# A change to a kernel

A Trainium2 kernel in raw Bass. Each change is traced through the code before it is run; then its result is given, and at the end why.

## The inputs

The reference program's inputs, by name, type and shape:

~~~text
L0_attn_x: float32 [4, 512, 128]
L0_attn_W_dq: float32 [64, 128]
L0_attn_W_uq: float32 [128, 64]
L0_attn_W_dkv: float32 [64, 128]
L0_attn_W_uk: float32 [128, 64]
L0_attn_W_uv: float32 [128, 64]
L0_attn_W_o: float32 [128, 128]
L0_ffn_router_w: float32 [128, 8]
L0_ffn_w0_kernel: float32 [8, 128, 688]
L0_ffn_w1_kernel: float32 [8, 128, 688]
L0_ffn_wo_kernel: float32 [8, 688, 128]
L1_attn_Wq: float32 [128, 128]
L1_attn_Wk: float32 [128, 128]
L1_attn_Wv: float32 [128, 128]
L1_attn_Wo: float32 [128, 128]
L1_attn_bo: float32 [128]
L1_ffn_Wr1: float32 [128, 32]
L1_ffn_br1: float32 [32]
L1_ffn_Wr2: float32 [32, 8]
L1_ffn_br2: float32 [8]
L1_ffn_Ws1: float32 [128, 512]
L1_ffn_bs1: float32 [512]
L1_ffn_Ws2: float32 [512, 128]
L1_ffn_bs2: float32 [128]
L1_ffn_We1: float32 [8, 128, 512]
L1_ffn_be1: float32 [8, 512]
L1_ffn_We2: float32 [8, 512, 128]
L1_ffn_be2: float32 [8, 128]
~~~

## The kernel

This version passes the check below. Parts that the changes do not touch are left out, as marked.

~~~python
from contextlib import ExitStack
import concourse.bass as bass
from concourse import mybir
F32 = mybir.dt.float32
F32R = mybir.dt.float32r
BF16 = mybir.dt.bfloat16
ALU = mybir.AluOpType
ACT = mybir.ActivationFunctionType
AX = mybir.AxisListType.X
P = 128
BATCH, SEQ, C = 4, 512, 128
TOK = BATCH * SEQ
TILES = TOK // P
QT = SEQ // P
BLOCKS = TOK // 512
EPS = 1e-5
G, E = 8, 8
GTOK = TOK // G
CAP = (int(2.0 * GTOK / E) + 3) // 4 * 4
HID0 = 688
HCH = -(-HID0 // P)
HP = 8 * -(-HID0 // (8 * HCH))
HSZ = [min(HP, HID0 - HP * c) for c in range(HCH)]
SLOTS = E * CAP
EP = SLOTS // P
HID1 = 512
ICH = HID1 // P
E1 = E + 1
RH = C // 4
NH = 16
HD = C // NH
KVL = 64
QUADS = NH // 4
UNITS = BATCH * QUADS
# ... lines 35 to 43 stand in the diff
CONST_AT = {}
CONST_N = 0
for _name, _n in CONST_PARTS:
    CONST_AT[_name] = (CONST_N, CONST_N + _n)
    CONST_N += _n
def constants():
    import numpy as np
    t = np.zeros((P, CONST_N), np.float32)
    def part(name):
        a, b = CONST_AT[name]
        return t[:, a:b]
    row = np.arange(P)[:, None]
    col = np.arange(P)[None, :]
    part("ident")[:] = row == col
    part("iota")[:] = np.arange(SLOTS)
    part("upper")[:] = row < col
    part("mask_qk")[:] = np.where(col > row, NEG, 0.0)
    part("mask_kq")[:] = np.where(row > col, NEG, 0.0)
    for e in range(E):
        part("sel")[e, e * P:(e + 1) * P] = 1.0
    part("rev")[:] = E - np.arange(E)
    part("slot0")[:] = CAP * np.arange(E)
    lane = np.arange(P) % 32
    part("q_lo")[:, 0] = np.where(lane // HD == 1, -1.0, 0.0)
    part("k_lo")[:, 0] = np.where(lane // HD == 2, -1.0, np.where((lane == MROW) | (lane == MROW + 1), 1.0, 0.0))
    part("k_one")[:, 0] = np.where((lane == MROW) | (lane == MROW + 1), 1.0, 0.0)
# ... lines 70 to 72 left out
        self.eng, self.sem, self.n, self.i, self.per = eng, sem, 0, None, 0
# ... lines 74 to 78 left out
        self.i, self.per, self.start = i, per, self.n
# ... lines 80 to 83 left out
def program(nc, a, const, out):
    ctx = ExitStack()
    with ctx:
# ... lines 87 to 90 left out
        def sems(phase, names):
            return {n: sem(f"{phase}_{n}") for n in names.split()}
        K = sb("consts", [P, CONST_N])
        def const_part(name):
            lo, hi = CONST_AT[name]
            return K[:, lo:hi]
        IDENT, IOTA, SEL = const_part("ident"), const_part("iota"), const_part("sel")
        REV, SLOT0 = const_part("rev"), const_part("slot0")
        Q_LO, K_LO, K_ONE = const_part("q_lo"), const_part("k_lo"), const_part("k_one")
        ident_b = sb("ident_b", [P, P], BF16)
        upper_b = sb("upper_b", [P, P], BF16)
        ones_b = sb("ones_b", [P, P], BF16)
        mask_qk_b = sb("mask_qk_b", [P, P], BF16)
        mask_kq_b = sb("mask_kq_b", [P, P], BF16)
        ones = sb("ones", [1, P])
        X = sb("X", [P, TILES, C])
        normed = sb("normed", [P, 2 * TOK])
        XN = normed[:, 0:TOK].rearrange("p (t c) -> p t c", t=TILES)
        XT = normed[:, TOK:2 * TOK]
# ... lines 110 to 117 left out
        lg, ex, raw, eq, key, m1, rest, m2, tmp8 = [te("r_" + n) for n in
                                                   "lg ex raw eq key m1 rest m2 tmp8".split()]
        m1_b, m1c_b, m2_b = te("r_m1b", BF16), te("r_m1cb", BF16), te("r_m2b", BF16)
        top, sm, rs, km, gate1, gate2, val1, val2, slot1, slot2 = [tt("t_" + n) for n in
                                                                   "top sm rs km gate1 gate2 val1 val2 slot1 slot2".split()]
        w1t, w2t, e2t, dent = [tt("t_" + n) for n in "w1 w2 e2 den".split()]
# ... lines 124 to 151 left out
        awk, at = {}, 0
        for n, rows, cols in (("dq", KVL, C), ("uq", C, KVL), ("dkv", KVL, C), ("uk", C, KVL), ("uv", C, KVL),
                              ("o", C, C), ("q1", C, C), ("k1", C, C), ("v1", C, C), ("o1", C, C),
                              ("uqT", KVL, C), ("woT0", C, C), ("mqT", C, C), ("keffT", KVL, C), ("veff", KVL, C), ("be1_rows", E1 * ICH, P)):
            awk[n] = wide_f[0:rows, at:at + cols]
            at += cols
        uqT, woT0, mqT, keffT, veff, be1_rows = [awk[n] for n in "uqT woT0 mqT keffT veff be1_rows".split()]
        wq_rep = sb("wq_rep", [P, NH, 4, HD])
        wk_rep = sb("wk_rep", [P, NH, 4, HD])
        wv = sb("wv", [C, C])
# ... lines 162 to 164 left out
        qs = [sb(f"qs{n}", [P, SEQ], F32R) for n in range(4)]
        ks = [sb(f"ks{n}", [P, SEQ], F32R) for n in range(4)]
        qk_hi = sb("qk_hi", [P, 2, SEQ], F32R)
        mx = sb("mx", [P, 2, QT, 4])
        nm = sb("nm", [4, 2, SEQ], F32R)
        vtok = XN
        va = [eo_f[:, 512 * n:512 * n + 512].rearrange("p (t r v) -> p t r v", t=QT, r=4) for n in range(4)]
        pt = wide_part(0, QT * 4 * SEQ).rearrange("p (s r q) -> p s r q", s=QT, r=4)
        osb = eo_f[:, 4 * 512:5 * 512]
        prod = wide_part(0, NH * NH * HD)
        pvp = wide_part(2, 2 * NH * HD * NH).rearrange("p (s x) -> p s x", s=2)
        ei_f = ei[:, :, :, :].rearrange("p e g c -> p (e g c)")
        o_all = ei_f[:, 0:TOK].rearrange("p (t c) -> p t c", t=TILES)
        o_rows = ei_f[:, TOK:2 * TOK].rearrange("p (t c) -> p t c", t=TILES)
        qk_t = eo_f[:, 0:4 * 2 * C].rearrange("p (s c) -> p s c", s=4)
        vT_t = eo_f[:, 1024:1024 + 4 * C].rearrange("p (s d h) -> p s d h", s=4, d=HD)
        sc_t = eo_f[:, 1536:1536 + 4 * NH * NH].rearrange("p (s q k) -> p s q k", s=4, q=NH)
        pr_t = eo_f[:, 2560:2560 + 4 * NH * NH].rearrange("p (s q k) -> p s q k", s=4, q=NH)
        hmax, hsum, hrec = [sb(n, [P, 4, NH]) for n in ("hmax", "hsum", "hrec")]
        pvs = sb("pvs", [P, 2, NH, HD])
        heads_d = nc.dram_tensor("heads_d", (BATCH, NH, SEQ, HD), F32).ap()
        orec = sb("orec", [P, 16])
        otmp = sb("otmp", [P, 16, HD])
        pairs = [ctx.enter_context(nc.psum_tensor(f"banks{n}", [P, 2, 512], F32)) for n in range(4)]
        B = [pairs[n // 2][:, n % 2, :] for n in range(8)]
        x_in, const_in, aw_in, f0_in, f1_in, consts_up, zeros_up, x_out = [
            sem(n) for n in "x_in const_in aw_in f0_in f1_in consts_up zeros_up x_out".split()]
        vec_self, act_self, pool_self = sem("vec_self"), sem("act_self"), sem("pool_self")
        x_done = sem("x_done")
        prep_ps, prep_sb = sem("prep_ps"), sem("prep_sb")
        ln = sems("ln", "var std xn xt_ps xt")
        F0 = ("logits shifted ex m1 p1 m1c p2 gates disp disp_ps ei w_up0 w_up1 up gelu hid down eo cmb "
              "eot_ps eot ct_ps ct out out_free")
        F1 = "ones_row h1_ps h1 logits shifted ex dlt e2 wpad wt_ps wt wb_ps wb up silu hw down osb out out_free"
        AT = ("v_ps v va a_full a_hi a_free qk mx_ps mx nm_hi nm nm_dma st exp pv os heads")
        MX = "qkv_ps qkv sub ex pv_free pv o o_out rows ot_ps ot out_ps"
        PH = [sems("f0a", F0), sems("at0", AT), sems("f0b", F0),
# ... lines 202 to 207 stand in the diff
                eng.wait_ge(s["nm"], u + 1)
                for part in range(2):
                    eng.dma_start(qs[j][MROW + part:MROW + part + 97:32, :].bitcast(F32), nm[:, part, :].bitcast(F32))\
                       .then_inc(s["nm_dma"], 16)
        @block.sync
        def _(sp):
            sp.dma_start(K[:, :], const).then_inc(const_in, 16)
            xv = a["L0_attn_x"].rearrange("b (t p) c -> p (b t) c", p=P)
            for q in range(4):
                sp.dma_start(X[:, 4 * q:4 * q + 4, :], xv[:, 4 * q:4 * q + 4, :]).then_inc(x_in, 16)
            sp.dma_start(rw[:, :], a["L0_ffn_router_w"]).then_inc(f0_in, 16)
            def load_expert(s, n, e):
                e = bass.ds(e, 1)
                sp.dma_start(w0_s[n][:, :], a["L0_ffn_w0_kernel"][e, :, :].rearrange("e m h -> m (e h)"))\
                  .then_inc(s[f"w_up{n}"], 16)
                sp.dma_start(w1_s[n][:, :], a["L0_ffn_w1_kernel"][e, :, :].rearrange("e m h -> m (e h)"))\
                  .then_inc(s[f"w_up{n}"], 16)
                wo = a["L0_ffn_wo_kernel"][e, :, :].rearrange("e h m -> (e h) m")
                sp.dma_start(wo_s[n][0:HP, 0:HCH - 1, :], wo[0:HP * (HCH - 1), :].rearrange("(c p) m -> p c m", p=HP))\
                  .then_inc(s[f"w_up{n}"], 16)
                sp.dma_start(wo_s[n][0:HSZ[-1], HCH - 1, :], wo[HP * (HCH - 1):HID0, :]).then_inc(s[f"w_up{n}"], 16)
            def experts(s):
                for n in range(2):
                    load_expert(s, n, n)
                with sp.Fori(0, E // 2 - 1) as i:
# ... lines 233 to 235 left out
            def maxima(s):
                nm_dmas(sp, s, [(0, 0), (1, 1)])
                with sp.Fori(0, 3) as i:
                    nm_dmas(sp, s, [(4 * i + 2 + n, (2 + n) % 4) for n in range(4)])
                nm_dmas(sp, s, [(14, 2), (15, 3)])
            def mixing(s):
                with sp.Fori(0, BATCH) as i:
                    for n in range(4):
                        sp.wait_ge(s["o"], 4 * i + n + 1)
                        sp.dma_start(heads_d[bass.ds(i, 1), :, P * n:P * n + P, :].rearrange("b h p d -> p (b h) d"),
                                     o_all[:, bass.ds(4 * i + n, 1), :].rearrange("p t (h d) -> p (t h) d", h=NH))\
                          .then_inc(s["o_out"], 16)
                    sp.wait_ge(s["o_out"], 64 * i + 64)
                    rows = heads_d[bass.ds(i, 1), :, :, :].rearrange("b h s d -> (b h s d)")
                    sp.dma_start(o_rows[:, bass.ds(4 * i, 4), :], rows.rearrange("(t p c) -> p t c", p=P, c=C))\
                      .then_inc(s["rows"], 16)
            experts(PH[0])
            maxima(PH[1])
# ... lines 254 to 262 left out
        def _(pool):
# ... lines 264 to 270 left out
            def combine_rows(s):
                pool.wait_ge(s["gates"], 1)
                for t in range(TILES):
                    for n, (sl, gate) in enumerate(((slot1, gate1), (slot2, gate2))):
                        ins = pool.tensor_scalar(cmb_tmp[:, n, :], IOTA, sl[:, t:t + 1], gate[:, t:t + 1],
                                                 ALU.is_equal, ALU.mult)
                    ch.step(ins)
                    ins = pool.tensor_tensor(wide[:, t, :], cmb_tmp[:, 0, :], cmb_tmp[:, 1, :], ALU.add)
                    ins.then_inc(s["cmb"], 1)
                    pool.wait_ge(s["cmb"], t + 1)
            def values(s):
                def fill(b, j):
                    pool.tensor_copy(va[j][:, :, :, 0:HD],
                                     vtok[:, bass.ds(4 * b, 4), 4 * HD * j:4 * HD * (j + 1)]
# ... lines 285 to 289 left out
                for j in range(4):
                    pool.memset(va[j][:, :, :, HD:HD + 1], 1.0)
# ... lines 292 to 297 left out
            def mixing(s):
                def weigh(u, j):
                    pool.wait_ge(s["ex"], u + 1)
                    p4 = pr_t[:, j, :, :].unsqueeze(2).to_broadcast([P, NH, HD, NH])
                    v4 = vT_t[:, j, :, :].unsqueeze(1).to_broadcast([P, NH, HD, NH])
                    pool.tensor_tensor(pvp[:, j % 2, :].rearrange("p (q d k) -> p q d k", q=NH, d=HD), p4, v4, ALU.mult)\
# ... lines 304 to 313 left out
            def bias_row(s):
                pool.wait_ge(ln["xt"], BLOCKS * s["half"] + 1)
# ... lines 316 to 323 left out
        def _(act):
# ... lines 325 to 343 left out
            def norm(s):
                act.wait_ge(ln["var"], s["half"] + 1)
                act.activation(std[:, :], std[:, :], ACT.Sqrt).then_inc(ln["std"], 1)
                for q in range(4):
                    act.wait_ge(ln["xt_ps"], BLOCKS * s["half"] + q + 1)
                    act.activation(XT[:, 512 * q:512 * q + 512], B[q % 2], ACT.Copy).then_inc(ln["xt"], 1)
            def mixture0(s):
# ... lines 351 to 353 left out
                for g in range(G):
                    act.wait_ge(s["disp_ps"], g + 1)
                    act.activation(ei[:, :, g, :], B[5 + g % 2].rearrange("p (e c) -> p e c", e=E), ACT.Copy)\
                       .then_inc(s["ei"], 1)
                act.sem_inc(s["eo"], 1)
                with act.Fori(0, E // 2) as i:
                    for n in range(2):
# ... lines 361 to 368 left out
                        act.activation(eo[:, :, bass.ds(2 * i + n, 1), :].rearrange("p g e c -> p g (e c)"),
                                       B[4].rearrange("p (g c) -> p g c", g=G), ACT.Copy).then_inc(s["eo"], 1)
                for g in range(G):
                    act.wait_ge(s["eot_ps"], g + 1)
                    act.activation(ei[:, g, :, :].rearrange("p a b -> p (a b)"), B[g % 2], ACT.Copy)\
                       .then_inc(s["eot"], 1)
            def mixture1(s):
                norm(s)
                act.wait_ge(f1_in, 16 * (E + 9))
                for q in range(BLOCKS):
                    act.wait_ge(s["h1_ps"], q + 1)
                    act.activation(h1[0:RH, 512 * q:512 * q + 512], B[2 + q % 2][0:RH, :], ACT.Relu,
                                   bias=br1c[:, 0:1]).then_inc(s["h1"], 1)
                act.wait_ge(s["shifted"], 1)
                act.activation(ex[:, :, :], lg[:, :, :], ACT.Exp).then_inc(s["ex"], 1)
                act.wait_ge(s["dlt"], 1)
                act.activation(e2t[:, :], e2t[:, :], ACT.Exp, scale=0.5).then_inc(s["e2"], 1)
                for q in range(BLOCKS):
                    act.wait_ge(s["wt_ps"], q + 1)
                    act.activation(wT[:, 512 * q:512 * q + 512], B[q % 2][0:VW, :], ACT.Copy).then_inc(s["wt"], 1)
                with act.Fori(0, BLOCKS) as i:
                    for e in range(E1):
                        if e < E:
                            act.wait_ge(s["wb_ps"], E * i + e + 1)
                            act.activation(wb[:, e % 2, :], B[4 + e % 2], ACT.Copy).then_inc(s["wb"], 1)
                        for c in range(ICH):
                            act.wait_ge(s["up"], E1 * ICH * i + ICH * e + c + 1)
                            act.activation(hs[:, e % 2, c, :], B[c], ACT.Silu, bias=be1c[:, e, c:c + 1])\
# ... lines 397 to 409 stand in the diff
                        act.wait_ge(s["nm_dma"], 32 * u)
                    act.activation(nm[:, 0, :], B[6][0:4, :], ACT.Identity, scale=-1.0).then_inc(s["nm_hi"], 1)
                def step(u, j, base, do):
                    n = base
                    for x in range(8):
                        kt, rp = x // 2, x % 2
                        q0 = P * kt
                        act.wait_ge(s["st"], 8 * u + x + 1)
                        act.activation(pt[:, kt, 2 * rp:2 * rp + 2, q0:SEQ], pairs[1 + rp][:, :, q0:SEQ],
                                       ACT.Exp, scale=SCALE).then_inc(s["exp"], 1)
                        if x in (0, 4) and "a" in do:
                            hi(n, x // 4)
                            n += 1
                        if x == 1 and "o" in do:
                            act.wait_ge(s["pv"], u)
                            act.activation(osb, B[7], ACT.Copy).then_inc(s["os"], 1)
# ... lines 426 to 435 stand in the diff
                        step(4 * i + 1 + n, (1 + n) % 4, 10 + 16 * i + 4 * n, "amo")
                step(13, 1, 58, "mo")
                step(14, 2, 60, "mo")
                step(15, 3, 62, "o")
                act.wait_ge(s["pv"], UNITS)
                act.activation(osb, B[7], ACT.Copy).then_inc(s["os"], 1)
            def mixing(s):
                norm(s)
                def evacuate(u, j):
                    act.wait_ge(s["qkv_ps"], u + 1)
                    if not (isinstance(u, int) and u < 4):
                        act.wait_ge(s["pv"], u - 3)
                        act.wait_ge(s["sub"], u - 3)
                    act.activation(qk_t[:, j, :], B[2 + j % 2][:, 0:2 * C], ACT.Copy)
                    act.activation(vT_t[:, j, :, :].rearrange("p d h -> p h d"),
                                   B[2 + j % 2][:, 2 * C:3 * C].rearrange("p (h d) -> p h d", h=NH), ACT.Copy)\
                       .then_inc(s["qkv"], 1)
                def exponentials(u, j):
                    act.wait_ge(s["sub"], u + 1)
                    act.activation(pr_t[:, j, :, :], sc_t[:, j, :, :], ACT.Exp, scale=SCALE).then_inc(s["ex"], 1)
                for u in range(4):
                    evacuate(u, u)
                exponentials(0, 0)
                with act.Fori(0, 3) as i:
                    for n in range(4):
# ... lines 461 to 464 left out
                for q in range(4):
                    act.wait_ge(s["ot_ps"], q + 1)
                    act.activation(XT[:, 512 * q:512 * q + 512], B[q % 2], ACT.Copy).then_inc(s["ot"], 1)
# ... lines 468 to 474 left out
        def _(dve):
            ch = Chain(dve, vec_self)
            def bc(col, n=E):
                return col.unsqueeze(2).to_broadcast([P, TILES, n])
            def bce(row):
                return row.unsqueeze(1).to_broadcast([P, TILES, E])
            dve.wait_ge(const_in, 16)
            dve.tensor_copy(ident_b[:, :], IDENT)
            dve.tensor_copy(upper_b[:, :], const_part("upper"))
            dve.tensor_copy(mask_qk_b[:, :], const_part("mask_qk"))
            dve.tensor_copy(mask_kq_b[:, :], const_part("mask_kq")).then_inc(consts_up, 1)
            def prep():
                dve.wait_ge(zeros_up, 1)
                k = 0
                def take(dst, rows, cols):
                    nonlocal k
                    dve.wait_ge(prep_ps, k + 1)
                    dve.tensor_copy(dst, B[k % 2][0:rows, 0:cols]).then_inc(prep_sb, 1)
                    k += 1
                def rep(dst):
                    nonlocal k
                    dve.wait_ge(prep_ps, k + 1)
                    for cp in range(3):
                        ins = dve.tensor_copy(dst[:, :, cp, :], B[k % 2][:, 0:C].rearrange("p (h d) -> p h d", h=NH))
# ... lines 499 to 507 left out
                take(wv[:, :], C, C)
# ... lines 509 to 512 left out
            def norm(s):
# ... lines 514 to 519 left out
                dve.tensor_scalar(std[:, :], mv[:, :, 1], EPS, None, ALU.add).then_inc(ln["var"], 1)
                dve.wait_ge(ln["std"], s["half"] + 1)
                ch.step(dve.reciprocal(rstd[:, :], std[:, :]))
                for t in range(TILES):
                    dve.tensor_scalar(XN[:, t, :], X[:, t, :], mv[:, t, 0:1], rstd[:, t:t + 1], ALU.subtract, ALU.mult)\
                       .then_inc(ln["xn"], 1)
            def softmax(s):
                dve.wait_ge(s["logits"], 1)
                lps = B[2][:, 0:TILES * E].rearrange("p (t e) -> p t e", e=E)
                ch.step(dve.tensor_reduce(top[:, :], lps, AX, ALU.max))
                dve.tensor_tensor(lg[:, :, :], lps, bc(top[:, :]), ALU.subtract).then_inc(s["shifted"], 1)
                dve.wait_ge(s["ex"], 1)
                ch.step(dve.tensor_reduce(sm[:, :], ex[:, :, :], AX, ALU.add))
                ch.step(dve.reciprocal(rs[:, :], sm[:, :]))
                ch.step(dve.tensor_tensor(raw[:, :, :], ex[:, :, :], bc(rs[:, :]), ALU.mult))
            def first_max(src, gate, one_hot):
                ch.step(dve.tensor_reduce(gate[:, :], src[:, :, :], AX, ALU.max))
                ch.step(dve.tensor_tensor(eq[:, :, :], src[:, :, :], bc(gate[:, :]), ALU.is_equal))
                ch.step(dve.tensor_tensor(key[:, :, :], eq[:, :, :], bce(REV), ALU.mult))
                ch.step(dve.tensor_reduce(km[:, :], key[:, :, :], AX, ALU.max))
                ch.step(dve.tensor_tensor(one_hot[:, :, :], key[:, :, :], bc(km[:, :]), ALU.is_equal))
            def slots(ps, one_hot, val, slot):
                ch.step(dve.tensor_scalar(eq[:, :, :], ps, float(CAP), None, ALU.is_lt))
                ch.step(dve.tensor_tensor(one_hot[:, :, :], one_hot[:, :, :], eq[:, :, :], ALU.mult))
                ch.step(dve.tensor_tensor(tmp8[:, :, :], ps, bce(SLOT0), ALU.add))
                ch.step(dve.tensor_tensor(tmp8[:, :, :], tmp8[:, :, :], one_hot[:, :, :], ALU.mult))
                ch.step(dve.tensor_reduce(slot[:, :], tmp8[:, :, :], AX, ALU.add))
                ch.step(dve.tensor_reduce(val[:, :], one_hot[:, :, :], AX, ALU.add))
                ch.step(dve.scalar_tensor_tensor(slot[:, :], slot[:, :], -1.0, val[:, :], ALU.add, ALU.add))
            def mixture0(s):
# ... lines 550 to 552 left out
                ch.step(dve.tensor_tensor(tmp8[:, :, :], raw[:, :, :], m1[:, :, :], ALU.mult))
# ... lines 554 to 560 left out
                dve.tensor_tensor(gate1[:, :], gate1[:, :], val1[:, :], ALU.mult).then_inc(s["hid"], 2)
# ... lines 562 to 564 left out
                dve.tensor_tensor(gate2[:, :], gate2[:, :], val2[:, :], ALU.mult).then_inc(s["gates"], 1)
                for t in range(TILES):
# ... lines 567 to 571 left out
                    dve.scalar_tensor_tensor(dsp[:, d, :], IOTA, slot2[:, t:t + 1], dsp[:, d, :], ALU.is_equal, ALU.add)\
                       .then_inc(s["disp"], 1)
                with dve.Fori(0, E // 2) as i:
                    for n in range(2):
                        for c in range(HCH):
                            m = HSZ[c]
                            dve.wait_ge(s["gelu"], 2 * HCH * i + HCH * n + c + 1)
                            dve.tensor_tensor(hid[0:m, c, :], gel[0:m, c % 2, :], B[2 + c % 2][0:m, :], ALU.mult)\
# ... lines 580 to 586 left out
            def add_half(s, q, ps):
                dve.wait_ge(s["out"], q + 1)
                xq = X[:, 4 * q:4 * q + 4, :].rearrange("p t c -> p (t c)")
                ins = dve.scalar_tensor_tensor(xq, ps, 0.5, xq, ALU.mult, ALU.add)
                ins.then_inc(s["out_free"], 1)
                dve.wait_ge(s["out_free"], q + 1)
            def mixture1(s, last):
# ... lines 594 to 596 left out
                ch.step(dve.scalar_tensor_tensor(rest[:, :, :], m1[:, :, :], -2.0, raw[:, :, :], ALU.mult, ALU.add))
                first_max(rest, gate2, m2)
                dve.tensor_tensor(e2t[:, :], gate2[:, :], gate1[:, :], ALU.subtract).then_inc(s["dlt"], 1)
                dve.wait_ge(s["e2"], 1)
                ch.step(dve.tensor_scalar(dent[:, :], e2t[:, :], 1.0, None, ALU.add))
                ch.step(dve.reciprocal(w1t[:, :], dent[:, :]))
                ch.step(dve.tensor_tensor(w2t[:, :], w1t[:, :], e2t[:, :], ALU.mult))
                ch.step(dve.tensor_tensor(m1[:, :, :], m1[:, :, :], bc(w1t[:, :]), ALU.mult))
                ch.step(dve.tensor_tensor(m2[:, :, :], m2[:, :, :], bc(w2t[:, :]), ALU.mult))
                dve.tensor_tensor(wpad[:, :, 0:E], m1[:, :, :], m2[:, :, :], ALU.add).then_inc(s["wpad"], 1)
                with dve.Fori(0, BLOCKS) as i:
                    for e in range(E):
                        dve.wait_ge(s["wb"], E * i + e + 1)
                        for c in range(ICH):
                            dve.wait_ge(s["silu"], E1 * ICH * i + ICH * e + c + 1)
                            dve.tensor_tensor(hs[:, e % 2, c, :], hs[:, e % 2, c, :], wb[:, e % 2, :], ALU.mult)\
                               .then_inc(s["hw"], 1)
                    dve.wait_ge(s["down"], i + 1)
                    dve.tensor_copy(osb1, B[6]).then_inc(s["osb"], 1)
                    dve.wait_ge(s["out"], i + 1)
                    xq = X[:, bass.ds(4 * i, 4), :].rearrange("p t c -> p (t c)")
                    dve.scalar_tensor_tensor(xq, B[7], 0.5, xq, ALU.mult, ALU.add).then_inc(
                        x_done if last else s["out_free"], 1)
                if not last:
                    dve.wait_ge(s["out_free"], BLOCKS)
            def attention(s):
                norm(s)
                def split(n, u, j, k):
# ... lines 625 to 631 stand in the diff
                    dve.scalar_tensor_tensor(nm[:, 1, :], B[6][0:4, :], -1.0, nm[:, 0, :].bitcast(F32),
# ... lines 633 to 683 stand in the diff
                    for n in range(4):
                        step(4 * i + 1 + n, i + (1 + n) // 4, (1 + n) % 4, 10 + 16 * i + 4 * n, "abmo")
                    ch.end(3)
# ... lines 687 to 693 stand in the diff
                    dve.wait_ge(s["qkv"], u + 1)
                    q4 = qk_t[:, j, 0:C].rearrange("p (q d) -> p q d", q=NH).unsqueeze(2).to_broadcast([P, NH, NH, HD])
                    k4 = qk_t[:, j, C:2 * C].rearrange("p (k d) -> p k d", k=NH).unsqueeze(1).to_broadcast([P, NH, NH, HD])
                    p4 = prod.rearrange("p (q k d) -> p q k d", q=NH, k=NH)
                    ch.step(dve.tensor_tensor(p4, q4, k4, ALU.mult))
                    ch.step(dve.tensor_reduce(sc_t[:, j, :, :], p4, AX, ALU.add))
                    ch.step(dve.tensor_reduce(hmax[:, j, :], sc_t[:, j, :, :], AX, ALU.max))
                    m3 = hmax[:, j, :].unsqueeze(2).to_broadcast([P, NH, NH])
                    dve.tensor_tensor(sc_t[:, j, :, :], sc_t[:, j, :, :], m3, ALU.subtract).then_inc(s["sub"], 1)
                def sums(u, j):
                    dve.wait_ge(s["ex"], u + 1)
                    ch.step(dve.tensor_reduce(hsum[:, j, :], pr_t[:, j, :, :], AX, ALU.add))
                    ch.step(dve.reciprocal(hrec[:, j, :], hsum[:, j, :]))
                def outputs(u, j):
                    dve.wait_ge(s["pv"], u + 1)
                    p4 = pvp[:, j % 2, :].rearrange("p (q d k) -> p q d k", q=NH, d=HD)
                    dve.tensor_reduce(pvs[:, j % 2, :, :], p4, AX, ALU.add).then_inc(s["pv_free"], 1)
                    dve.wait_ge(s["pv_free"], u + 1)
                    r3 = hrec[:, j, :].unsqueeze(2).to_broadcast([P, NH, HD])
                    dve.tensor_tensor(o_all[:, bass.ds(u, 1), :].rearrange("p t (q d) -> p (t q) d", q=NH),
                                      pvs[:, j % 2, :, :], r3, ALU.mult).then_inc(s["o"], 1)
                scores(0, 0)
                scores(1, 1)
                sums(0, 0)
                with dve.Fori(0, 3) as i:
# ... lines 719 to 730 left out
                for q in range(4):
                    dve.wait_ge(s["out_ps"], q + 1)
                    xq = X[:, 4 * q:4 * q + 4, :].rearrange("p t c -> p (t c)")
                    ch.step(dve.tensor_tensor(xq, B[2 + q], xq, ALU.add))
# ... lines 735 to 743 left out
        def _(pe):
# ... lines 745 to 748 left out
            def prep():
                k = 0
                def give(need, rows, cols, lhsT=None, rhs=None, tr=None):
                    nonlocal k
                    pe.wait_ge(prep_sb, need)
                    o = B[k % 2][0:rows, 0:cols]
# ... lines 755 to 775 left out
            def norm(s):
                for t in range(TILES):
                    pe.wait_ge(ln["xn"], TILES * s["half"] + t + 1)
                    if t % 4 == 0 and t >= 8:
                        pe.wait_ge(ln["xt"], BLOCKS * s["half"] + t // 4 - 1)
                    ins = pe.transpose(B[(t // 4) % 2][:, P * (t % 4):P * (t % 4) + P], XN[:, t, :], IDENT)
                    if t % 4 == 3:
                        ins.then_inc(ln["xt_ps"], 1)
            def xt_tile(t):
                return XT[:, P * t:P * t + P]
            def mixture0(s):
                norm(s)
                pe.wait_ge(f0_in, 16)
                for t in range(TILES):
                    pe.wait_ge(ln["xt"], BLOCKS * s["half"] + t // 4 + 1)
                    ins = pe.matmul(B[2][:, E * t:E * t + E], xt_tile(t), rw[:, :], start=True, stop=True)
# ... lines 792 to 796 left out
                pe.matmul(ps, upper_b[:, :], m1_b[:, :, :], start=True, stop=False, skip_group_check=True)
                pe.matmul(par(ps, 1), ones_b[:, :], par(m1_b[:, :, :], 0), start=False, stop=True,
                          skip_group_check=True).then_inc(s["p1"], 1)
                pe.wait_ge(s["m1c"], 1)
                ps = B[4][:, 0:TILES * E].rearrange("p (t e) -> p t e", e=E)
                pe.matmul(ps, upper_b[:, :], m2_b[:, :, :], start=True, stop=False, skip_group_check=True)
                pe.matmul(par(ps, 1), ones_b[:, :], par(m2_b[:, :, :], 0), start=False, stop=False, skip_group_check=True)
                for k in range(2):
                    for j in range(2):
                        ins = pe.matmul(par(ps, k), ones_b[:, :], par(m1c_b[:, :, :], j), start=False,
                                        stop=(k == 1 and j == 1), skip_group_check=True)
# ... lines 808 to 817 left out
                with pe.Fori(0, E // 2) as i:
                    for n in range(2):
                        pe.wait_ge(s[f"w_up{n}"], 64 * i + 64)
                        xin = ei[:, bass.ds(2 * i + n, 1), :, :].rearrange("p e g c -> p (e g c)")
# ... lines 822 to 829 left out
                        for c in range(HCH):
                            m = HSZ[c]
                            hc = slice(HP * c, HP * c + m)
# ... lines 833 to 869 left out
            def mixture1(s):
                norm(s)
                pe.wait_ge(f1_in, 16 * (E + 9))
                for q in range(BLOCKS):
                    pe.wait_ge(ln["xt"], BLOCKS * s["half"] + q + 1)
                    if q >= 2:
                        pe.wait_ge(s["h1"], q - 1)
                    pe.matmul(B[2 + q % 2][0:RH, :], wr1[:, :], XT[:, 512 * q:512 * q + 512], start=True, stop=True)\
                      .then_inc(s["h1_ps"], 1)
                pe.wait_ge(s["ones_row"], 1)
                pe.wait_ge(s["h1"], BLOCKS)
# ... lines 881 to 890 left out
                pe.wait_ge(s["wt"], BLOCKS)
                with pe.Fori(0, BLOCKS) as i:
                    xin = XT[:, bass.ds(512 * i, 512)]
                    wrow = wT[:, bass.ds(512 * i, 512)]
                    pe.matmul(B[6], be2r[0:E1, :], wT[0:E1, bass.ds(512 * i, 512)], start=True, stop=False)
                    def up(e):
                        if e < E:
                            pe.matmul(B[4 + e % 2], SEL[0:VW, P * e:P * e + P], wrow, start=True, stop=True)\
                              .then_inc(s["wb_ps"], 1)
                        for c in range(ICH):
                            if e >= 1:
                                pe.wait_ge(s["silu"], E1 * ICH * i + ICH * (e - 1) + c + 1)
                            pe.matmul(B[c], u1[:, e, P * c:P * c + P], xin, start=True, stop=True)\
                              .then_inc(s["up"], 1)
                    def down(e):
                        for c in range(ICH):
                            if e < E:
                                pe.wait_ge(s["hw"], E * ICH * i + ICH * e + c + 1)
                            else:
                                pe.wait_ge(s["silu"], E1 * ICH * i + ICH * e + c + 1)
                            ins = pe.matmul(B[6], d1[:, e, c, :], hs[:, e % 2, c, :], start=False,
                                            stop=(e == E and c == ICH - 1))
                        if e == E:
                            ins.then_inc(s["down"], 1)
                    up(0)
                    for e in range(E):
                        up(e + 1)
                        down(e)
                    down(E)
                    pe.wait_ge(s["osb"], i + 1)
                    for k in range(4):
                        ins = pe.transpose(B[7][:, P * k:P * k + P], osb1[:, P * k:P * k + P], IDENT)
# ... lines 923 to 943 stand in the diff
                def heads_turn(n, u):
                    pe.wait_ge(s["a_free"], n)
                    pe.wait_ge(s["os"], u + 1)
# ... lines 947 to 961 stand in the diff
                    if not (isinstance(u, int) and u == 0 and x < 2):
                        pe.wait_ge(s["exp"], 8 * u + x - 1)
                    for k in range(2):
                        r = 2 * rp + k
                        h = slice(32 * r, 32 * r + 32)
                        pe.matmul(pairs[1 + rp][:, k, q0:q0 + P], ident_b[:, :], mask_kq_b[:, :],
                                  start=True, stop=False, skip_group_check=True)
                        ins = pe.matmul(pairs[1 + rp][:, k, q0:SEQ], ks[j][h, P * kt:P * kt + P], qs[j][h, q0:SEQ],
                                        start=False, stop=True, skip_group_check=True)
                    ins.then_inc(s["st"], 1)
                def weigh(u, j, kt, q0, q1):
                    if kt == 0 and q0 == 0:
                        pe.wait_ge(s["va"], u + 1)
                        if not (isinstance(u, int) and u == 0):
                            pe.wait_ge(s["os"], u)
                    pe.wait_ge(s["exp"], 8 * u + 2 * kt + 2)
                    for r in range(4):
                        ins = pe.matmul(B[7][32 * r:32 * r + 32, q0:q1], va[j][:, kt, r, :], pt[:, kt, r, q0:q1],
                                        start=(kt == 0 and q0 == 0), stop=(kt == QT - 1), skip_group_check=True)
                    if kt == QT - 1:
                        ins.then_inc(s["pv"], 1)
                def step(u, b, j, base, do):
                    n = base
                    pe.wait_ge(s["a_free"], base)
# ... lines 986 to 992 stand in the diff
                            n += 1
                        if x == 2 and "m" in do:
                            max_rows(n, u + 1, (j + 1) % 4)
                            n += 1
                        if x == 4 and "a" in do:
                            project(n, b + 1 if j else b, (j + 3) % 4, 1)
                            n += 1
# ... lines 1000 to 1020 stand in the diff
                        step(4 * i + 1 + n, i + (1 + n) // 4, (1 + n) % 4, 10 + 16 * i + 4 * n, "abmo")
                step(13, 3, 1, 58, "bmo")
                step(14, 3, 2, 60, "mo")
                step(15, 3, 3, 62, "o")
                for x in range(2):
                    weigh(UNITS - 1, 3, *WEIGH_LAST[x])
                heads_turn(63, UNITS - 1)
            def mixing(s):
                norm(s)
                for t in range(TILES):
                    pe.wait_ge(ln["xt"], BLOCKS * s["half"] + t // 4 + 1)
                    if t >= 2:
                        pe.wait_ge(s["qkv"], t - 1)
                    pe.matmul(B[2 + t % 2][:, 0:3 * C], xt_tile(t), wqkv[:, :], start=True, stop=True)\
                      .then_inc(s["qkv_ps"], 1)
                pe.wait_ge(s["qkv"], TILES)
                for b in range(BATCH):
                    if b >= 2:
                        pe.wait_ge(s["ot"], b - 1)
                    pe.wait_ge(s["rows"], 16 * b + 16)
                    for k in range(4):
                        ins = pe.transpose(B[b % 2][:, P * k:P * k + P], o_rows[:, 4 * b + k, :], IDENT)
                    ins.then_inc(s["ot_ps"], 1)
                for t in range(TILES):
                    pe.wait_ge(s["ot"], t // 4 + 1)
                    o = B[2 + t // 4][:, P * (t % 4):P * (t % 4) + P]
                    pe.matmul(o, xt_tile(t), woT1[:, :], start=True, stop=False)
# ... lines 1048 to 1062 left out
def kernel(**inputs):
# ... lines 1064 to 1074 left out
    out = nc.dram_tensor("out_x", (BATCH, SEQ, C), F32, kind="ExternalOutput").ap()
# ... lines 1076 to 1078 left out
~~~

## The check

Each version is built for the chip and then run in the instruction-level simulator with its race detector on. The run must end, and the outputs must be finite and agree with the reference within bounds. A version can fail by a data race, a semaphore race, a deadlock, NaN or inf, wrong values, a read of memory that it has not written, or a refusal by the build. The simulator fills memory that was never written with NaN and refuses most reads of bytes that still belong to an earlier tile.

## Change 1, to the kernel above

~~~diff
--- before.py
+++ after.py
@@ -35,9 +35,12 @@
 SCALE = float(HD) ** -0.5
 NEG = -1e30
 MROW = 3 * HD
+MAXIMA = [(2, 0, 1), (0, 0, 4), (2, 1, 1), (1, 0, 2), (2, 2, 1), (1, 2, 2), (2, 3, 1)] + [(3, r, 1) for r in range(4)]
+NMAX = len(MAXIMA)
+MAX_FIRST = [0, 2, 3, 5, 6, 8, 9, 10]
+MAX_SECOND = {0: 1, 2: 4, 4: 7}
 WEIGH = [(kt, q, q + (SEQ - P * kt) // 2) for kt in range(QT) for q in (P * kt, P * kt + (SEQ - P * kt) // 2)][:5]
 WEIGH_LAST = [(QT - 2, SEQ - P, SEQ), (QT - 1, SEQ - P, SEQ)]
-MAX_ORDER = [(qt, r) for r in range(4) for qt in (QT - 1, 0, QT - 2, 1)]
 VW = 32
 CONST_PARTS = [("ident", P), ("iota", SLOTS), ("upper", P), ("mask_qk", P), ("mask_kq", P),
                ("sel", E * P), ("rev", E), ("slot0", E), ("q_lo", 1), ("k_lo", 1), ("k_one", 1)]
@@ -202,6 +205,8 @@
               sems("f1a", F1), sems("at1", MX), sems("f1b", F1)]
         for half, s in enumerate(PH):
             s["half"] = half
+        def projected(n):
+            return 2 + n if isinstance(n, int) and n < 6 else 6
         block = ctx.enter_context(nc.Block())
         def nm_dmas(eng, s, units):
             for u, j in units:
@@ -397,13 +402,11 @@
                                .then_inc(s["silu"], 1)
             def attention(s):
                 norm(s)
-                for q in range(4):
-                    act.wait_ge(s["v_ps"], q + 1)
-                    act.activation(vtok[:, 4 * q:4 * q + 4, :].rearrange("p t c -> p (t c)"), B[2 + q], ACT.Copy)\
-                       .then_inc(s["v"], 1)
                 def hi(n, k):
                     act.wait_ge(s["a_full"], n + 1)
-                    act.activation(qk_hi[:, k, :], B[6], ACT.Identity, bias=(K_ONE if k else 0.0)).then_inc(s["a_hi"], 1)
+                    if isinstance(n, int) and 2 <= n < 6:
+                        act.wait_ge(s["a_free"], n - 1)
+                    act.activation(qk_hi[:, k, :], B[projected(n)], ACT.Identity, bias=(K_ONE if k else 0.0)).then_inc(s["a_hi"], 1)
                 def max_hi(n, u, j):
                     act.wait_ge(s["a_full"], n + 1)
                     if not (isinstance(u, int) and u == 0):
@@ -426,10 +429,13 @@
                         if x == 2 and "m" in do:
                             max_hi(n, u + 1, (j + 1) % 4)
                             n += 1
-                for u in range(3):
-                    hi(2 * u, 0)
-                    hi(2 * u + 1, 1)
+                for n in range(6):
+                    hi(n, n % 2)
                 max_hi(6, 0, 0)
+                for q in range(4):
+                    act.wait_ge(s["v_ps"], q + 1)
+                    act.activation(vtok[:, 4 * q:4 * q + 4, :].rearrange("p t c -> p (t c)"), B[2 + q], ACT.Copy)\
+                       .then_inc(s["v"], 1)
                 step(0, 0, 7, "am")
                 with act.Fori(0, 3) as i:
                     for n in range(4):
@@ -625,7 +631,7 @@
                     dve.wait_ge(s["a_full"], n + 1)
                     dve.wait_ge(s["a_hi"], 2 * u + k + 1)
                     dst, lo = ((qs, Q_LO), (ks, K_LO))[k]
-                    dve.scalar_tensor_tensor(dst[j][:, :], qk_hi[:, k, :].bitcast(F32), lo, B[6], ALU.mult, ALU.add)\
+                    dve.scalar_tensor_tensor(dst[j][:, :], qk_hi[:, k, :].bitcast(F32), lo, B[projected(n)], ALU.mult, ALU.add)\
                        .then_inc(s["a_free"], 1)
                 def max_lo(n, u, j):
                     dve.wait_ge(s["nm_hi"], u + 1)
@@ -633,51 +639,54 @@
                                              ALU.mult, ALU.subtract).then_inc(s["nm"], 1)
                     dve.wait_ge(s["nm"], u + 1)
                     dve.sem_inc(s["a_free"], 1)
-                def maxima(u, j, x):
-                    qt, r = MAX_ORDER[x]
-                    dve.wait_ge(s["mx_ps"], 16 * u + x + 1)
+                def maxima(u, j, g):
+                    qt, r0, heads = MAXIMA[g]
+                    dve.wait_ge(s["mx_ps"], NMAX * u + g + 1)
                     hi_k = P * (qt + 1)
-                    dve.tensor_reduce(mx[:, j % 2, qt, r:r + 1], B[x % 2][:, 0:hi_k], AX, ALU.max).then_inc(s["mx"], 1)
-                def heads_out(n, u, b, j):
+                    dve.tensor_reduce(mx[:, j % 2, qt, r0:r0 + heads], B[(NMAX * j + g) % 2][:, 0:heads * hi_k]
+                                      .rearrange("p (r k) -> p r k", r=heads), AX, ALU.max).then_inc(s["mx"], 1)
+                def heads_out(n, u):
                     dve.wait_ge(s["a_full"], n + 1)
+                    if not (isinstance(u, int) and u == 0):
+                        dve.wait_ge(s["heads"], u)
                     o = B[6].rearrange("p (k v) -> p k v", v=VW)
                     ch.step(dve.reciprocal(orec[:, :], o[:, :, HD]))
                     rec = orec[:, :].unsqueeze(2).to_broadcast([P, 16, HD])
-                    ins = dve.tensor_tensor(otmp[:, :, :], o[:, :, 0:HD], rec, ALU.mult)
-                    ins.then_inc(s["a_free"], 1)
+                    dve.tensor_tensor(otmp[:, :, :], o[:, :, 0:HD], rec, ALU.mult).then_inc(s["a_free"], 1)
+                def heads_add(n, u, b, j):
                     dve.wait_ge(s["a_free"], n + 1)
                     o4 = otmp[:, :, :].rearrange("p (t r) d -> p t (r d)", r=4)
                     cols = slice(4 * HD * j, 4 * HD * (j + 1))
                     xs = X[:, bass.ds(4 * b, 4), cols]
                     dve.tensor_tensor(xs, xs, o4, ALU.add).then_inc(s["heads"], 1)
-                    dve.wait_ge(s["heads"], u + 1)
                 def step(u, b, j, base, do):
                     n = base
                     for x in range(8):
                         if "b" in do:
-                            maxima(u + 2, (j + 2) % 4, 2 * x)
-                            maxima(u + 2, (j + 2) % 4, 2 * x + 1)
-                        if x == 1 and "a" in do:
-                            split(n, u + 3, (j + 3) % 4, 0)
+                            maxima(u + 2, (j + 2) % 4, MAX_FIRST[x])
+                        if x == 7 and "o" in do:
+                            heads_add(n - 1, u - 1, b if j else b - 1, (j + 3) % 4)
+                        if x in (1, 5) and "a" in do:
+                            split(n, u + 3, (j + 3) % 4, x // 4)
                             n += 1
                         if x == 3 and "m" in do:
                             max_lo(n, u + 1, (j + 1) % 4)
                             n += 1
-                        if x == 5 and "a" in do:
-                            split(n, u + 3, (j + 3) % 4, 1)
+                        if x == 6 and "o" in do:
+                            heads_out(n, u - 1)
                             n += 1
-                        if x == 6 and "o" in do:
-                            heads_out(n, u - 1, b if j else b - 1, (j + 3) % 4)
-                            n += 1
+                        if "b" in do and x in MAX_SECOND:
+                            maxima(u + 2, (j + 2) % 4, MAX_SECOND[x])
                 dve.sem_inc(s["mx"], 1)
-                for u in range(3):
-                    split(2 * u, u, u, 0)
-                    split(2 * u + 1, u, u, 1)
-                for x in range(16):
-                    maxima(0, 0, x)
+                for n in range(2):
+                    split(n, 0, 0, n)
+                for g in range(NMAX):
+                    maxima(0, 0, g)
+                    if g % 2 and g < 8:
+                        split(2 + g // 2, 1 + g // 4, 1 + g // 4, g // 2 % 2)
                 max_lo(6, 0, 0)
-                for x in range(16):
-                    maxima(1, 1, x)
+                for g in range(NMAX):
+                    maxima(1, 1, g)
                 step(0, 0, 0, 7, "abm")
                 with dve.Fori(0, 3) as i:
                     ch.loop(i, 4)
@@ -687,7 +696,9 @@
                 step(13, 3, 1, 58, "bmo")
                 step(14, 3, 2, 60, "mo")
                 step(15, 3, 3, 62, "o")
-                heads_out(63, UNITS - 1, 3, 3)
+                heads_out(63, UNITS - 1)
+                heads_add(63, UNITS - 1, 3, 3)
+                dve.wait_ge(s["heads"], UNITS)
             def mixing(s):
                 norm(s)
                 def scores(u, j):
@@ -923,21 +934,15 @@
                     ins.then_inc(s["out"], 1)
             def attention(s):
                 norm(s)
-                for t in range(TILES):
-                    pe.wait_ge(ln["xt"], BLOCKS * s["half"] + t // 4 + 1)
-                    ins = pe.matmul(B[2 + t // 4][:, P * (t % 4):P * (t % 4) + P], xt_tile(t), wv[:, :],
-                                    start=True, stop=True)
-                    if t % 4 == 3:
-                        ins.then_inc(s["v_ps"], 1)
-                pe.wait_ge(s["v"], 4)
+                pe.wait_ge(ln["xt"], BLOCKS * (s["half"] + 1))
                 def project(n, b, j, k):
-                    if not (isinstance(n, int) and n == 0):
+                    if not (isinstance(n, int) and n < 6):
                         pe.wait_ge(s["a_free"], n)
                     w = (wq_rep, wk_rep)[k][:, 4 * j:4 * j + 4, :, :].rearrange("p r s d -> p (r s d)")
-                    pe.matmul(B[6], w, XT[:, bass.ds(SEQ * b, SEQ)], start=True, stop=True).then_inc(s["a_full"], 1)
+                    pe.matmul(B[projected(n)], w, XT[:, bass.ds(SEQ * b, SEQ)], start=True, stop=True).then_inc(s["a_full"], 1)
                 def max_rows(n, u, j):
                     pe.wait_ge(s["a_free"], n)
-                    pe.wait_ge(s["mx"], 16 * u + 17)
+                    pe.wait_ge(s["mx"], NMAX * (u + 1) + 1)
                     for qt in range(QT):
                         ins = pe.transpose(B[6][0:4, P * qt:P * qt + P], mx[:, j % 2, qt, :], IDENT)
                     ins.then_inc(s["a_full"], 1)
@@ -947,15 +952,19 @@
                     for qt in range(QT):
                         ins = pe.transpose(B[6][:, P * qt:P * qt + P], osb[:, P * qt:P * qt + P], IDENT)
                     ins.then_inc(s["a_full"], 1)
-                def rows(u, j, x):
-                    qt, r = MAX_ORDER[x]
+                def rows(u, j, g):
+                    qt, r0, heads = MAXIMA[g]
+                    bank = B[(NMAX * j + g) % 2]
                     hi_k = P * (qt + 1)
-                    h = slice(32 * r, 32 * r + 32)
-                    pe.wait_ge(s["mx"], 16 * u + x)
-                    pe.matmul(B[x % 2][:, P * qt:P * qt + P], ident_b[:, :], mask_qk_b[:, :],
+                    pe.wait_ge(s["mx"], NMAX * u + g)
+                    pe.matmul(bank[:, 0:heads * hi_k].rearrange("p (r k) -> p r k", r=heads)[:, :, P * qt:hi_k],
+                              ident_b[:, :], mask_qk_b[:, :].unsqueeze(1).to_broadcast([P, heads, P]),
                               start=True, stop=False, skip_group_check=True)
-                    pe.matmul(B[x % 2][:, 0:hi_k], qs[j][h, P * qt:P * qt + P], ks[j][h, 0:hi_k],
-                              start=False, stop=True, skip_group_check=True).then_inc(s["mx_ps"], 1)
+                    for r in range(r0, r0 + heads):
+                        h = slice(32 * r, 32 * r + 32)
+                        ins = pe.matmul(bank[:, hi_k * (r - r0):hi_k * (r - r0 + 1)], qs[j][h, P * qt:P * qt + P],
+                                        ks[j][h, 0:hi_k], start=False, stop=True, skip_group_check=True)
+                    ins.then_inc(s["mx_ps"], 1)
                 def scores(u, j, x):
                     kt, rp = x // 2, x % 2
                     q0 = P * kt
@@ -986,7 +995,7 @@
                     pe.wait_ge(s["nm_dma"], 32 * (u + 1))
                     for x in range(8):
                         if "b" in do:
-                            rows(u + 2, (j + 2) % 4, 2 * x)
+                            rows(u + 2, (j + 2) % 4, MAX_FIRST[x])
                         scores(u, j, x)
                         if x == 0 and "a" in do:
                             project(n, b + 1 if j else b, (j + 3) % 4, 0)
@@ -1000,21 +1009,26 @@
                         if x == 6 and "o" in do:
                             heads_turn(n, u - 1)
                             n += 1
-                        if "b" in do:
-                            rows(u + 2, (j + 2) % 4, 2 * x + 1)
+                        if "b" in do and x in MAX_SECOND:
+                            rows(u + 2, (j + 2) % 4, MAX_SECOND[x])
                         if x < 2 and "o" in do:
                             weigh(u - 1, (j + 3) % 4, *WEIGH_LAST[x])
                         if x > 2:
                             weigh(u, j, *WEIGH[x - 3])
-                for u in range(3):
-                    project(2 * u, 0, u, 0)
-                    project(2 * u + 1, 0, u, 1)
-                pe.wait_ge(s["a_free"], 6)
-                for x in range(16):
-                    rows(0, 0, x)
+                for n in range(6):
+                    project(n, 0, n // 2, n % 2)
+                pe.wait_ge(s["a_free"], 2)
+                for g in range(NMAX):
+                    rows(0, 0, g)
                 max_rows(6, 0, 0)
-                for x in range(16):
-                    rows(1, 1, x)
+                for t in range(TILES):
+                    ins = pe.matmul(B[2 + t // 4][:, P * (t % 4):P * (t % 4) + P], xt_tile(t), wv[:, :],
+                                    start=True, stop=True)
+                    if t % 4 == 3:
+                        ins.then_inc(s["v_ps"], 1)
+                for g in range(NMAX):
+                    rows(1, 1, g)
+                pe.wait_ge(s["v"], 4)
                 step(0, 0, 0, 7, "abm")
                 with pe.Fori(0, 3) as i:
                     for n in range(4):
~~~

### Trace

1. Hunks in order.
   - Constants: `MAXIMA` (11 groups `(qt, r0, heads)`), `NMAX`=11, `MAX_FIRST` and `MAX_SECOND` replace `MAX_ORDER`.
   - `projected(n)`: banks 2..7 for n<6, else 6.
   - ACT: V evacuation moves behind `max_hi(6,0,0)`. `hi` reads `B[projected(n)]` and waits on `a_free`.
   - DVE: `split` reads the same bank. `maxima` reduces groups. `heads_out` is cut in two (`orec`, `otmp`, `X`, `heads`). The prologue interleaves splits with maxima.
   - PE: projections go first and V matmuls later. `rows` packs up to four heads in one bank, and the `mx` counts change.

2. Group order. x=0 gives 0,1; x=1 gives 2; x=2 gives 3,4; x=3 gives 5; x=4 gives 6,7; x=5,6,7 give 8,9,10. PE and DVE both place FIRST before SECOND, so each runs 0..10. Every (qt,r) pair appears: qt0 takes 4 heads, qt1 2+2, qt2 1×4, qt3 1×4, which is 16 entries of `mx`.

3. Bank parity: `B[(NMAX * j + g) % 2]`. Unit 0 g=10 is bank 0, and unit 1 g=0 is 11%2=1. Unit 3 g=10 is 43, bank 1, and unit 4 (j=0) starts in bank 0. Alternation holds across units.

4. `mx` counts. DVE starts with `sem_inc(s["mx"], 1)`. Group m waits `NMAX * u + g` = m, which means m-1 groups are done, so m-2 (same bank) is drained. First: m=0 waits 0 and m=1 waits 1. Middle: u=5,g=3 waits 58, so groups 0..56 are done. Last: u=15,g=10 waits 175, so groups 0..173 are done. `max_rows` waits `NMAX * (u + 1) + 1`: 12 for unit 0, all 11 drained. DVE waits `mx_ps` m+1, one increment per group on its last matmul. These agree.

5. Prologue projections. `pe.wait_ge(ln["xt"], BLOCKS * (s["half"] + 1))` is 8 for half 1, so XT is complete and norm's banks 0,1 are drained. n=0..5 write banks 2,3,4,5,6,7. Is `qk_hi[:, k]` overwritten too early? hi(2) waits `a_free` ≥1, which is split 0; hi(5) waits 4, which is split 3. That is exactly the previous reader of the same k.

6. DVE prologue splits: after n=0,1, g=1,3,5,7 give n=2,3,4,5, with u=1,1,2,2 and k=0,1,0,1. The `a_hi` waits are 3,4,5,6. rows(0) needs `qs[0]`, `ks[0]`, and `pe.wait_ge(s["a_free"], 2)` supplies them. `max_rows(6,0,0)` waits `a_free` 6, so bank 6 (n=4), banks 2..5 and bank 7 have all been read before the transposes, the V matmuls and `weigh`. rows(1) inherits that wait for `qs[1]`.

7. Removed waits: the old `v` ≥4 preceded the projections. V now writes banks 2..5 after `a_free` 6, and `pe.wait_ge(s["v"], 4)` still precedes `step(0...)`, whose first scores write those banks. ACT reaches V only after max_hi(6), which needs only `a_full` 7 from PE. No cycle forms.

8. Can the steady step deadlock? PE x=2 waits `a_free` base+1 from the split at DVE x=1, behind groups 0,1,2, which PE issued by x=1. PE x=4 waits for max_lo behind groups up to 5, issued at x=3. PE x=6 waits for the split at x=5 behind group 8, issued at x=5. `heads_out` at x=6 follows group 9, issued before `heads_turn`. Each wait looks backward only. In the loop n is an expression, so `projected` gives 6, matching `max_rows` and `heads_turn`.

9. `heads_out` and `heads_add`. Is `otmp` or `orec` overwritten early? heads_out(u) waits `heads` ≥u, so add(u-1) is done, and that add itself waited `a_free` after the multiply. In step 15, heads_out(62,14) makes `a_free` 63 and the add at x=7 waits n-1+1=63. The tail waits 64 and then `heads` 16 before X is read again. One `ch.step` per unit remains, four per loop trip.

10. Shapes and written bits for `rows`. g=1: 4×128=512 fp32, one bank. g=3: 2×256=512. The mask matmul streams `mask_qk_b` with a zero step over `heads` (512 moving columns at most) to the diagonal blocks, with `start=True`. The Trainium skill's PSUM page says this clears the bits of the whole bank in the quadrants written and sets only the columns written. For g=3, head 0 then overwrites columns 0..127 and adds on 128..255; head 1 overwrites 256..383 and adds on 384..511. Values are right in issue order. The reduce reads [P,heads,hi_k] into [P,heads]: legal.

11. Are the matmuls inside one group free to collide? `h = slice(32 * r, 32 * r + 32)` slices both `qs[j][h, ...]` and `ks[j][h, ...]`, so the row tile is r. In g=1, r=0,1,2,3 use row tiles 0,32,64,96, all with 128 output partitions, all into `bank`, columns 0..127, 128..255, 256..383, 384..511. Nothing stands between them: `ins.then_inc(s["mx_ps"], 1)` comes once, after the loop, and the only wait is before the mask. The Trainium skill's tensor engine page says matmuls of different row tiles run concurrently, starting about 4 ns apart. Its PSUM page says different row tiles may not access one bank at the same time, that software must synchronise them, and that such writes into one bank × quadrant raise `PSUM_COLLISION` at four or more fp32 columns. Disjoint columns do not help.

12. Is this pattern new? The old `rows` put one head in a bank, and the next group in that bank waited on `mx`. `scores` gives each head its own bank through `pairs[1 + rp][:, k, ...]`. The mask matmul uses all 128 rows, so it shares its rows with every tile. `weigh` shares bank 7 among column tiles with K=128, which is allowed. So packing heads by row tile in g=1, g=3 and g=5 is introduced here, first met at rows(0,0,1).

13. Weighing. Counts, bank reuse, prologue order and the split head output all close. The one open place is unsynchronised row-tile writes into one PSUM bank, present on every schedule in the two- and four-head groups. In strict queue order the numbers would be correct, so wrong values are not expected to show first. The forecast is a PSUM bank conflict reported in the first four-head group; the doubt is whether the detector separates row tiles of one engine.

Verdict before the run: it fails with a data race (chance of passing: 45 in 100).

### Result

The version failed with a data race.

~~~text
PsumBankConflict: PSUM bank conflict (core 0): PE WRITE(banks0) and the earlier PE WRITE(banks0) both use PSUM bank 1, partitions 0-31, and nothing orders them: the earlier instruction is PE instruction #399 and engine PE is only synchronized with PE instructions through #391. PSUM collision: two Tensor Engine matmuls from different row tiles (stationary operands at SBUF partitions 0 and 32, tiling mode 32x128) write the same PSUM bank quadrant (partitions 0-127 and 0-127) without ordering. The PE array runs different row tiles of one tiling mode concurrently; on trn2 this is NRT error 1004 (PSUM_COLLISION) at 4 or more fp32 columns per matmul and silently wrong sums at 1-2 columns.
Prior Instruction I-4309 :  PE Matmult out=[dt.float32@banks0_set+512:[[1024, 128], [1, 128]]] in=[dt.float32r@ks0_set:[[512, 32], [1, 128]], dt.float32r@qs0_set:[[512, 32], [1, 128]]] start_tensor_calc=False stop_tensor_calc=True tile_size=(32, 128) tile_position=(0, 0) 
Current Instruction I-4310 :  PE Matmult out=[dt.float32@banks0_set+640:[[1024, 128], [1, 128]]] in=[dt.float32r@ks0_set+16384:[[512, 32], [1, 128]], dt.float32r@qs0_set+16384:[[512, 32], [1, 128]]] start_tensor_calc=False stop_tensor_calc=True tile_size=(32, 128) tile_position=(32, 0) 
~~~

## Trying a fix

Step 11 found it: I-4309 (PE #399) and I-4310 are heads r=0 and r=1 of group g=1, at tile positions (0, 0) and (32, 0), writing bank 1. Each later head needs a completion wait; groups g=3 and g=5 need it too.

~~~diff
--- before.py
+++ after.py
@@ -642,5 +642,5 @@
                 def maxima(u, j, g):
                     qt, r0, heads = MAXIMA[g]
-                    dve.wait_ge(s["mx_ps"], NMAX * u + g + 1)
+                    dve.wait_ge(s["mx_ps"], 16 * u + sum(m[2] for m in MAXIMA[:g + 1]))
                     hi_k = P * (qt + 1)
                     dve.tensor_reduce(mx[:, j % 2, qt, r0:r0 + heads], B[(NMAX * j + g) % 2][:, 0:heads * hi_k]
@@ -961,9 +961,12 @@
                               ident_b[:, :], mask_qk_b[:, :].unsqueeze(1).to_broadcast([P, heads, P]),
                               start=True, stop=False, skip_group_check=True)
+                    before = sum(m[2] for m in MAXIMA[:g])
                     for r in range(r0, r0 + heads):
                         h = slice(32 * r, 32 * r + 32)
-                        ins = pe.matmul(bank[:, hi_k * (r - r0):hi_k * (r - r0 + 1)], qs[j][h, P * qt:P * qt + P],
-                                        ks[j][h, 0:hi_k], start=False, stop=True, skip_group_check=True)
-                    ins.then_inc(s["mx_ps"], 1)
+                        if r > r0:
+                            pe.wait_ge(s["mx_ps"], 16 * u + before + r - r0)
+                        pe.matmul(bank[:, hi_k * (r - r0):hi_k * (r - r0 + 1)], qs[j][h, P * qt:P * qt + P],
+                                  ks[j][h, 0:hi_k], start=False, stop=True, skip_group_check=True)\
+                          .then_inc(s["mx_ps"], 1)
                 def scores(u, j, x):
                     kt, rp = x // 2, x % 2
~~~

Each head now increments mx_ps, and the next head in its bank waits for that completion. The eleven groups hold 16 heads, so DVE waits for 16 * u plus the heads through g, ending at 256. PE waits only on its own earlier matmuls, so no cycle is added. A count slip or a later fault hidden behind this early stop remains possible, but the rest of the trace recounts cleanly. Chance of passing: 85 in 100.

The patched version passed the check.

The pass confirms that the message is gone and that the mx_ps counts close in the simulator; the patched version was not run on a chip. The patch cures the fault: five waits per unit stand exactly between row tiles that share a bank. It gives up the overlap of the heads inside g=1, g=3 and g=5, but keeps the packing, the single mask matmul and the single reduction per group. No other printed place needs the same mending.

## Why change 1 failed

The deciding rule stands in the message and the Trainium skill's PSUM page: different row tiles of one tiling mode may not write one bank × quadrant unordered, and disjoint columns do not help. The original `rows` had one head per group, alternated banks and waited on `mx` before reusing one. A chip would be harmed too: at four or more fp32 columns the skill page measured error 1004.

The trace in hindsight. The forecast was right. Step 11 decided it. Step 12 rightly separated this from `scores`, where each head has its own bank, and from `weigh`, which uses column tiles. Recounted: unit 5 g=3 waits 58, unit 15 g=10 waits 175, and the prologue splits wait `a_hi` 3, 4, 5, 6. The result settles step 13's doubt whether the detector separates row tiles of one engine: it does. The patched version's pass agrees in the simulator with the closed checks on prologue order, `projected(n)` and the split head output, which it keeps. Whether the failing version's sums would have come out right was not run.

To carry over. When a change packs several matmuls into one PSUM bank, list the partitions of each one's SBUF operands and of its output: matmuls in different row tiles whose outputs touch the same bank × quadrant need separate banks or a wait on the earlier one's completion, even on disjoint columns, while those of one row tile may share.
